# Prologue reordering with split weight semaphores, and a fixed table for spreading the row-max banks over the slots

A Trainium2 kernel in raw Bass, reviewed for correctness before it was run.

## The reference

~~~python
import numpy as np
import jax
import jax.numpy as jnp
def _softmax(x, axis=-1):
    return jax.nn.softmax(x, axis=axis)
def _gelu(x):
    return jax.nn.gelu(x, approximate=True)
def _silu(x):
    return jax.nn.silu(x)
def _sigmoid(x):
    return jax.nn.sigmoid(x)
def _layernorm(x, axis=-1, eps=1e-05):
    m = jnp.mean(x, axis=axis, keepdims=True)
    v = jnp.var(x, axis=axis, keepdims=True)
    return (x - m) / jnp.sqrt(v + eps)
def _scatter_add(tgt, idx, src, axis=0):
    return tgt.at[idx].add(src)
def _segment_sum(src, seg, n):
    return jax.ops.segment_sum(src, seg, n)
kernel_name = 'mk_prb_d1_jaxref_r4_f24f47'
def setup_inputs(seed: int=0):
    np.random.seed(seed)
    _w = jnp.asarray
    def _L0_attn_setup():
        import jax, jax.numpy as jnp
        import numpy as np
        B, T, D, H = (2, 512, 256, 16)
        Dh = D // H
        def _rope(q, k):
            t = q.shape[2]
            dh = q.shape[3]
            inv_freq = 1.0 / 10000.0 ** (jnp.arange(0, dh, 2, dtype=jnp.float32) / dh)
            pos = jnp.arange(t, dtype=jnp.float32)
            freqs = pos[:, None] * inv_freq[None, :]
            sin = jnp.sin(freqs)[None, None]
            cos = jnp.cos(freqs)[None, None]
            def rot(x):
                xe, xo = (x[..., ::2], x[..., 1::2])
                re = xe * cos - xo * sin
                ro = xe * sin + xo * cos
                return jnp.stack([re, ro], axis=-1).reshape(x.shape)
            return (rot(q), rot(k))
        key = jax.random.key(seed)
        k1, k2, k3 = jax.random.split(key, 3)
        s = 1.0 / np.sqrt(D)
        return {'x': jax.random.normal(k1, (B, T, D), dtype=jnp.float32), 'w_qkv': jax.random.normal(k2, (3 * D, D), dtype=jnp.float32) * s, 'b_qkv': jnp.zeros((3 * D,), dtype=jnp.float32), 'w_out': jax.random.normal(k3, (D, D), dtype=jnp.float32) * s, 'b_out': jnp.zeros((D,), dtype=jnp.float32)}
    _L0_attn_in = _L0_attn_setup()
    def _L0_ffn_setup():
        import jax, jax.numpy as jnp
        import numpy as np
        B, S, IN, OUT, E, R = (8, 1024, 256, 256, 8, 8)
        LORA_ALPHA = 16
        SCALING = LORA_ALPHA / R
        key = jax.random.key(seed)
        k = jax.random.split(key, 6)
        x = jax.random.normal(k[0], (B, S, IN), dtype=jnp.float32)
        base_w = jax.random.normal(k[1], (OUT, IN), dtype=jnp.float32) * 0.02
        base_b = jnp.zeros((OUT,), dtype=jnp.float32)
        lora_A = jax.random.normal(k[2], (IN, R), dtype=jnp.float32) * 0.02
        lora_B = jax.random.normal(k[3], (E, R, OUT), dtype=jnp.float32) * 0.02
        router_w = jax.random.normal(k[4], (E, IN), dtype=jnp.float32) * 0.02
        router_b = jnp.zeros((E,), dtype=jnp.float32)
        return {'x': x, 'base_w': base_w, 'base_b': base_b, 'lora_A': lora_A, 'lora_B': lora_B, 'router_w': router_w, 'router_b': router_b}
    _L0_ffn_in = _L0_ffn_setup()
    _d = {'L0_attn_x': _L0_attn_in['x'], 'L0_attn_w_qkv': _L0_attn_in['w_qkv'], 'L0_attn_b_qkv': _L0_attn_in['b_qkv'], 'L0_attn_w_out': _L0_attn_in['w_out'], 'L0_attn_b_out': _L0_attn_in['b_out'], 'L0_ffn_base_w': _L0_ffn_in['base_w'], 'L0_ffn_base_b': _L0_ffn_in['base_b'], 'L0_ffn_lora_A': _L0_ffn_in['lora_A'], 'L0_ffn_lora_B': _L0_ffn_in['lora_B'], 'L0_ffn_router_w': _L0_ffn_in['router_w'], 'L0_ffn_router_b': _L0_ffn_in['router_b']}
    _x0 = _d['L0_attn_x']
    _d['L0_attn_x'] = jax.random.normal(jax.random.fold_in(jax.random.key(seed), 1), (16, 1024, 256), dtype=_x0.dtype)
    del _x0
    return _d
def reference(L0_attn_x, L0_attn_w_qkv, L0_attn_b_qkv, L0_attn_w_out, L0_attn_b_out, L0_ffn_base_w, L0_ffn_base_b, L0_ffn_lora_A, L0_ffn_lora_B, L0_ffn_router_w, L0_ffn_router_b):
    def _L0_attn_ref(x, w_qkv, b_qkv, w_out, b_out):
        import jax, jax.numpy as jnp
        import numpy as np
        B, T, D, H = (2, 512, 256, 16)
        Dh = D // H
        def _rope(q, k):
            t = q.shape[2]
            dh = q.shape[3]
            inv_freq = 1.0 / 10000.0 ** (jnp.arange(0, dh, 2, dtype=jnp.float32) / dh)
            pos = jnp.arange(t, dtype=jnp.float32)
            freqs = pos[:, None] * inv_freq[None, :]
            sin = jnp.sin(freqs)[None, None]
            cos = jnp.cos(freqs)[None, None]
            def rot(x):
                xe, xo = (x[..., ::2], x[..., 1::2])
                re = xe * cos - xo * sin
                ro = xe * sin + xo * cos
                return jnp.stack([re, ro], axis=-1).reshape(x.shape)
            return (rot(q), rot(k))
        b, t, d = x.shape
        qkv = x @ w_qkv.T + b_qkv
        q, k, v = jnp.split(qkv, 3, axis=-1)
        q = q.reshape(b, t, H, Dh).transpose(0, 2, 1, 3)
        k = k.reshape(b, t, H, Dh).transpose(0, 2, 1, 3)
        v = v.reshape(b, t, H, Dh).transpose(0, 2, 1, 3)
        q, k = _rope(q, k)
        scores = jnp.einsum('bhtd,bhsd->bhts', q, k) / jnp.sqrt(jnp.float32(Dh))
        causal = jnp.tril(jnp.ones((t, t), dtype=bool))[None, None]
        scores = jnp.where(causal, scores, -jnp.inf)
        probs = jax.nn.softmax(scores, axis=-1)
        out = jnp.einsum('bhts,bhsd->bhtd', probs, v)
        out = out.transpose(0, 2, 1, 3).reshape(b, t, d)
        return out @ w_out.T + b_out
    def _L0_ffn_ref(x, base_w, base_b, lora_A, lora_B, router_w, router_b):
        import jax, jax.numpy as jnp
        import numpy as np
        B, S, IN, OUT, E, R = (8, 1024, 256, 256, 8, 8)
        LORA_ALPHA = 16
        SCALING = LORA_ALPHA / R
        result = jnp.einsum('bsd,od->bso', x, base_w) + base_b
        logits = jnp.einsum('bsd,ed->bse', x, router_w) + router_b
        gating = jax.nn.softmax(logits, axis=-1).astype(jnp.bfloat16)
        mid = jnp.einsum('bsd,dr->bsr', x, lora_A)
        lora_out = jnp.einsum('bsr,erd,bse->bsd', mid, lora_B, gating.astype(jnp.float32))
        return result + lora_out * SCALING
    x = L0_attn_x
    xn = _layernorm(x, axis=-1)
    x = x + _L0_attn_ref(xn, L0_attn_w_qkv, L0_attn_b_qkv, L0_attn_w_out, L0_attn_b_out) + _L0_ffn_ref(xn, L0_ffn_base_w, L0_ffn_base_b, L0_ffn_lora_A, L0_ffn_lora_B, L0_ffn_router_w, L0_ffn_router_b)
    return x
_drawn_inputs = setup_inputs
def setup_inputs(seed=0):
    import zlib
    import numpy as np
    out = dict(_drawn_inputs(seed))
    spreads = {'L0_attn_b_qkv': (0.0, 0.1),
     'L0_attn_b_out': (0.0, 0.1),
     'L0_ffn_base_b': (0.0, 0.1),
     'L0_ffn_router_b': (0.0, 0.8)}
    factors = {'L0_ffn_lora_A': 4.522, 'L0_ffn_lora_B': 4.584, 'L0_ffn_router_w': 8.0}
    for name, (base, spread) in spreads.items():
        noise = np.random.default_rng([zlib.crc32(name.encode()), seed]).standard_normal(out[name].shape)
        drawn = base * np.exp(spread * noise) if base else spread * noise
        out[name] = jnp.asarray(drawn.astype(out[name].dtype))
    for name, factor in factors.items():
        out[name] = (out[name] * factor).astype(out[name].dtype)
    return out
~~~

## The kernel before

This version passed the check below.

Parts that the change does not touch are left out, as marked.

~~~python
from contextlib import ExitStack
import concourse.bass as bass
from concourse import mybir
B, T, D, H, DH = 16, 1024, 256, 16, 16
E, R = 8, 8
SCALING = 2.0
EPS = 1e-5
SCORE_SCALE = DH ** -0.5
P = 128
BLK = T // P
KD = D // P
HALF = T // 2
QH = 4
QUADS = H // QH
VC = DH + 1
NML = R + E
PARTS = 3
STACK = 6 * DH
STACK_DMAS = 6
MROWS = STACK + PARTS
Q_PART_ROW, K_PART_ROW = (2, 1, 0), (0, 1, 2)
MASKED = -1e30
REGIONS = []
PV_UNITS = []
# ... lines 25 to 29 left out
NREG = len(REGIONS)
SLOTS = NREG * QUADS
MASK_REGIONS = [r for r, (kind, half, j, _) in enumerate(REGIONS) if j >= 4 * half]
EXP_RING, MAX_RING, PT_RING, LAG = 3, 3, 12, 3
PV_AT = [(u[3][-1] + LAG) % NREG for u in PV_UNITS]
HALF_END = [max(u[3][-1] for u in PV_UNITS if u[0] == h) for h in range(2)]
MAX_BANKS = []
for _i in range(BLK):
    _c0 = min(_i + 1, 4) * P
    _n = min(QH, HALF // _c0)
    MAX_BANKS += [(_i, 0, 0, _c0, list(range(a, a + _n))) for a in range(0, QH, _n)]
    if _i >= 4:
        _c1 = (_i - 3) * P
        _n = min(QH, HALF // _c1)
        MAX_BANKS += [(_i, 1, HALF, _c1, list(range(a, a + _n))) for a in range(0, QH, _n)]
NMAX = len(MAX_BANKS)
MT_SLOT = 13
assert 2 * NREG % PT_RING == 0 and 2 * NREG % EXP_RING == 0
UNIT = ((18, 21), (27, 28), (34, 35), (41, 42))
T_AT = (5, 8, 10, 12)
TASKS = sorted(
    [(2, "stack3", 3)]
    + [(s, "load_ln", c) for c, s in enumerate((0, 0, 5, 8))] + [(s, "stats", c) for c, s in enumerate((2, 4, 7, 9))]
    + [(s, "norm", c) for c, s in enumerate((4, 7, 9, 11))] + [(s, "T", c) for c, s in enumerate(T_AT)]
    + [(14 + c, "O", c) for c in range(4)] + [(15 + c, "store", c) for c in range(4)] + [(28, "load_x", 0)]
    + [(UNIT[u // 2][u % 2], "QK", u) for u in range(8)]
    + [(e, "rotated", u) for u, (_, e) in enumerate(UNIT)] + [(e + 2, "part0", u) for u, (_, e) in enumerate(UNIT)]
    + [(e + 2, "left0", u) for u, (_, e) in enumerate(UNIT)] + [(e + 4, "part1", u) for u, (_, e) in enumerate(UNIT)]
    + [(e + 4, "left1", u) for u, (_, e) in enumerate(UNIT)] + [(e + 5, "write", u) for u, (_, e) in enumerate(UNIT)]
    + [(s, "V", i) for i, s in enumerate((23, 26, 32, 33, 39, 50, 51, 52))]
    + [(48, "stack", 0), (50, "stack", 1), (58, "stack", 2)]
    + [(53, "gate_logits", 0), (54, "gate_exp", 0), (56, "gates", 0), (58, "GT", 0)] + [(49 + 2 * c, "bias", c) for c in range(4)]
    + [(s, "F", c) for c, s in enumerate((60, 63, 68, 69))]
)
LOAD = {"O": (0.9, 0.7), "stats": (0.0, 1.0), "norm": (0.0, 0.5), "T": (0.9, 0.0), "QK": (1.8, 1.4), "V": (1.0, 0.6),
        "gates": (0.0, 1.2), "gate_logits": (0.0, 0.3), "GT": (0.9, 0.0), "F": (2.6, 0.7)}
PV_LOAD = {"A": 1.8, "B": 1.9, "C": 1.0}
MAX_WINDOWS = [(0, 13), (13, 31), (31, 49), (53, 67)]
def spread_max():
    load = [[0.5, 0.9 if s % NREG == 6 else 0.0] for s in range(SLOTS)]
    for s, k, _ in TASKS:
        for n in range(2):
            load[s][n] += LOAD.get(k, (0.0, 0.0))[n]
    for g in range(QUADS):
        for _, k, _, regions in PV_UNITS:
            load[g * NREG + (regions[-1] + LAG) % NREG][0] += PV_LOAD[k]
    table = [(s // NREG, range(0)) for s in range(SLOTS)]
    for g, (start, end) in enumerate(MAX_WINDOWS):
        count = [0] * SLOTS
        for _ in range(NMAX):
            s = min(range(start, end), key=lambda n: (max(load[n][0] + 0.28, load[n][1] + 0.62) - max(load[n]), max(load[n])))
            count[s] += 1
            load[s][0] += 0.28
            load[s][1] += 0.62
        for s in range(start, end):
            table[s] = (g, range(sum(count[:s]), sum(count[:s + 1])))
    return table
MAX_AT = spread_max()
BANK_KINDS = ("O", "T", "QK", "V", "GT", "F", "MT")
MTS = [(18 * g + MT_SLOT, "MT", g) for g in range(QUADS)]
BANK_ORDER = [(k, i) for s, k, i in sorted(TASKS + MTS, key=lambda x: (x[0], x[1] == "MT")) if k in BANK_KINDS]
NBANK = len(BANK_ORDER)
PERIOD0_ORDER = [x for x in BANK_ORDER if x[0] != "O"]
LAST_ORDER = [x for x in BANK_ORDER if x[0] == "O" or x in [("MT", g) for g in range(QUADS - 1)]]
FIRST_ORDER = [("T", c) for c in range(4)] + [("QK", u) for u in range(8)] + [("V", i) for i in range(BLK)]
FIRST_ORDER += [("GT", 0)] + [("F", c) for c in range(4)] + [("MT", -1)]
NFIRST = len(FIRST_ORDER)
END_BASE = NFIRST - 4 + NBANK * (B - 1) + len(LAST_ORDER)
def attention_ffn_block(nc, x_in, wqk_in, bqk_in, wv_in, bv_in, base_in, wout_in, lora_in, bo_in, bb_in, cos_in, sin_in, out):
    f32, bf16 = mybir.dt.float32, mybir.dt.bfloat16
    ALU, ACT, AX = mybir.AluOpType, mybir.ActivationFunctionType, mybir.AxisListType.X
    x_blocks = x_in.rearrange("b (n p) d -> b p n d", p=P)
    out_blocks = out.rearrange("b (n p) d -> b p n d", p=P)
    parts_dram = [nc.dram_tensor(f"parts{n}_dram", (2, H, PARTS, DH, T), bf16, kind="Internal").ap() for n in range(2)]
    rsum_dram = nc.dram_tensor("rsum_dram", (2, QH, HALF), f32, kind="Internal").ap()
    with ExitStack() as ctx:
        def sb(name, shape, dt=f32):
            return ctx.enter_context(nc.sbuf_tensor(name, shape, dt))
        def sem(name):
            return ctx.enter_context(nc.semaphore(name))
# ... lines 110 to 150 left out
        oev = sb("oev", [P, 2, HALF])
        su = sb("su", [QH * BLK, P])
        su_inv = sb("su_inv", [QH * BLK, P])
        oc = sb("oc", [P, 2, T])
        sc = sb("sc", [P, T])
        exp_ps = [ctx.enter_context(nc.psum_tensor(f"exp_ps{n}", [P, HALF], f32)) for n in range(EXP_RING)]
        max_ps = [ctx.enter_context(nc.psum_tensor(f"max_ps{n}", [P, HALF], f32)) for n in range(MAX_RING)]
        pv_ps = ctx.enter_context(nc.psum_tensor("pv_ps", [P, HALF], f32))
        misc = ctx.enter_context(nc.psum_tensor("misc", [P, HALF], f32))
        weights_landed = sem("weights_landed")
        ident_ready = sem("ident_ready")
        consts_ready = sem("consts_ready")
        bias_ready = sem("bias_ready")
        pool_steps = sem("pool_steps")
        x_landed = [sem(f"x_landed{n}") for n in range(2)]
        mv_ready = sem("mv_ready")
        stat_steps = sem("stat_steps")
        rstd_steps = sem("rstd_steps")
        xn_ready = sem("xn_ready")
# ... lines 170 to 199 left out
        NHALF = 2 * NREG
        DIAG = 2 * len(MASK_REGIONS)
        def misc_count(b, kind, idx):
            if b is None:
                return FIRST_ORDER.index((kind, idx))
# ... lines 205 to 210 left out
        def is_zero(v):
            return isinstance(v, int) and v == 0
        def wait_alone(eng, semaphore, count):
            if not isinstance(count, int):
                count = eng.to_reg(count)
# ... lines 216 to 242 left out
        def _(sp):
# ... lines 244 to 247 left out
            def load_ln(bn, c):
                if not (is_zero(bn) and c < 2):
                    wait_alone(sp, xn_ready, bn * 4 + c - 1)
                sp.dma_start(x_ln[c % 2][:], x_blocks[bn][:, 2 * c:2 * c + 2, :]).then_inc(ln_landed[c % 2], 16)
            def store(n, bp, par, c):
                wait_alone(sp, misc_drained, n + 1)
                sp.dma_start(out_blocks[bp][:, 2 * c:2 * c + 2, :], x[par][:, 2 * c:2 * c + 2, :]).then_inc(stored, 16)
            def write_parts(bn, par, u):
                qk, half = u // 2, u % 2
                wait_alone(sp, rot_steps, bn * 16 + u * 4 + 4)
                dst = parts_dram[par][qk].rearrange("h p (d e) t -> p h d e t", e=2)[:, :, :, :, half * HALF:(half + 1) * HALF]
                for n in range(PARTS):
                    row = (Q_PART_ROW, K_PART_ROW)[qk][n]
                    sp.dma_start(dst[row], parts[:, n]).then_inc(parts_landed, 16)
            def load_stack(bn, par, g):
                wait_alone(sp, parts_landed, (bn + 1) * 16 * 4 * PARTS)
                if not is_zero(bn):
                    wait_alone(sp, scored, bn * (2 * SLOTS) - 2 * SLOTS + NHALF * (g + 1))
                for st, qk in ((qs[g], 0), (ks[g], 1)):
                    src = parts_dram[par][qk, g * QH:(g + 1) * QH].rearrange("h p r t -> (p r) h t")
                    for row, first_part, last_part in ((0, 0, PARTS), (3 * DH, 1 - qk, PARTS - qk), (5 * DH, 2 - 2 * qk, 3 - 2 * qk)):
                        sp.dma_start(st[row:row + (last_part - first_part) * DH, :, :], src[first_part * DH:last_part * DH]).then_inc(stack_landed[g], 16)
            def max_rows(bt, g):
                wait_alone(sp, mrow_ready, bt * QUADS + g + 1)
                for c in range(PARTS):
                    sp.dma_start(qs[g][STACK + c:STACK + c + 1, :, :], mrow[:, c, :]).then_inc(rows_landed[g], 16)
            def half_out(b, g, half):
                hh = g // 2
                if half == 0 and g % 2 == 0:
                    if not (is_zero(b) and hh == 0):
                        if not is_zero(b):
                            wait_alone(sp, misc_filled, misc_count(b, "O", 3) + 1)
                wait_alone(sp, evacuated, b * 8 + g * 2 + half + 1)
                if half == 0 and not (is_zero(b) and g == 0):
                    wait_alone(sp, recip_ready, b * QUADS + g)
                for a in range(QH):
                    row = (g % 2 * QH + a) * DH
                    sp.dma_start(oc[row:row + DH, hh, half * HALF:(half + 1) * HALF], oev[32 * a:32 * a + DH, half, :]).then_inc(halves_landed[half], 16)
                sp.dma_start(su[half * QH * BLK // 2:(half + 1) * QH * BLK // 2, :],
                             oev[DH:P:32, half, :]).then_inc(halves_landed[half], 16)
            def sums_out(b, g):
                q = b * QUADS + g
                wait_alone(sp, recip_ready, q + 1)
                if not (is_zero(b) and g == 0):
                    wait_alone(sp, sc_landed, q * 32)
                sp.dma_start(rsum_dram.rearrange("f a (c t) -> (f a c) t", t=P), su_inv[:, :]).then_inc(rsum_landed, 16)
                wait_alone(sp, rsum_landed, (q + 1) * 16)
                if g % 2 == 0 and not (is_zero(b) and g == 0):
                    wait_alone(sp, attn_ready, b * 2 + g // 2)
                row = g % 2 * QH * DH
                for half in range(2):
                    sp.dma_start(sc[row:row + QH * DH, half * HALF:(half + 1) * HALF],
                                 rsum_dram[half].unsqueeze(1).broadcast_to([QH, DH, HALF])).then_inc(sc_landed, 16)
            def first():
                load_ln(0, 0)
                load_ln(0, 1)
                for dst, src in ((wqk, wqk_in), (bqk, bqk_in), (cos, cos_in), (sin, sin_in), (wv, wv_in), (base, base_in),
                                 (wout, wout_in), (lora, lora_in), (bv, bv_in), (bo, bo_in), (bb, bb_in)):
                    sp.dma_start(dst[:], src).then_inc(weights_landed, 16)
                load_ln(0, 2)
                load_ln(0, 3)
                load_x(0, 0)
                load_x(1, 1)
                for u in range(4):
                    write_parts(0, 0, u)
                for g in range(3):
                    load_stack(0, 0, g)
                max_rows(0, 0)
            def period(b, par):
                for s in range(SLOTS):
                    g, r = divmod(s, NREG)
# ... lines 319 to 334 left out
                            load_stack(b + 1, 1 - par, idx)
                        elif kind == "load_ln":
                            load_ln(b + 1, idx)
                        elif kind == "load_x" and not is_zero(b):
                            load_x(b + 1, 1 - par)
                        elif kind == "store":
                            store(misc_count(b, "O", idx), b - 1, 1 - par, idx)
                        elif kind == "write":
                            write_parts(b + 1, 1 - par, idx)
                    if r == MT_SLOT and has_next(b, g):
                        if g < QUADS - 1:
                            max_rows(b, g + 1)
                        else:
                            max_rows(b + 1, 0)
            def end():
                half_out(B - 1, QUADS - 1, 1)
                sums_out(B - 1, QUADS - 1)
                for c in range(4):
                    store(END_BASE + c, B - 1, 1, c)
                wait_alone(sp, stored, 64 * B)
                wait_alone(sp, rsum_landed, 16 * QUADS * B)
                wait_alone(sp, parts_landed, 16 * 4 * PARTS * B)
            run_periods(sp, first, period, end)
        @block.tensor
        def _(pe):
            def bank_free(n):
                if not is_zero(n):
                    pe.wait_ge(misc_drained, n)
            def nothing():
                pass
            def transposes(bn, c):
                bank_free(misc_of(bn, "T", c))
                pe.wait_ge(xn_ready, bn * 4 + c + 1)
                for k in range(KD):
                    for m in range(2):
                        last = nc.tensor.transpose(misc[:, k * 256 + m * P:k * 256 + (m + 1) * P], xn[c % 2][:, m, k * P:(k + 1) * P], identf[:])
                last.then_inc(misc_filled, 1)
            def project_qk(bn, u, between=nothing):
                bank_free(misc_of(bn, "QK", u))
                tile_, half = 2 * (u // 4) + u % 2, u // 2 % 2
# ... lines 375 to 378 left out
                last.then_inc(misc_filled, 1)
            def project_v(bn, i):
                bank_free(misc_of(bn, "V", i))
                for k in range(KD):
                    last = nc.tensor.matmul(misc[:, 0:D + NML], xnT[:, k, i * P:(i + 1) * P], wv[:, k, :], start=(k == 0), stop=(k == KD - 1))
                last.then_inc(misc_filled, 1)
            def transpose_gates(bn):
                bank_free(misc_of(bn, "GT", 0))
                pe.wait_ge(gate_steps, bn * 6 + 6)
                for c in range(BLK // 2):
                    last = nc.tensor.transpose(misc[:, c * P:(c + 1) * P], gm[:, 2 * c:2 * c + 2, :, :].rearrange("p n e r -> p (n e r)"), identf[:])
                last.then_inc(misc_filled, 1)
            def ffn(bn, c, between=nothing):
                bank_free(misc_of(bn, "F", c))
                for m in range(2):
# ... lines 394 to 430 left out
            def score_bank(b, g, r, a):
# ... lines 432 to 435 left out
                if at_quad == 0:
                    pe.wait_ge(rows_landed[g], (b + 1) * 48)
                if not (isinstance(n, int) and n < EXP_RING):
                    pe.wait_ge(exped, n - EXP_RING + 1)
                ps = exp_ps[at_quad % EXP_RING]
                if kind == "A":
# ... lines 442 to 450 left out
            def pv_unit(b, par, g, unit):
                half, kind, j, regions = unit
                q0 = b * (2 * SLOTS) + g * NHALF
                if regions[0] == 0 and g == 0:
                    pe.wait_ge(v_ready, b * BLK + BLK)
                pe.wait_ge(exped, q0 + 2 * regions[-1] + 2)
                if j >= 4 * half:
                    pe.wait_ge(masked, (b * QUADS + g) * DIAG + 2 * MASK_REGIONS.index(regions[-1]) + 2)
                if j == 0 and not (is_zero(b) and g == 0 and half == 0):
                    pe.wait_ge(evacuated, (b * QUADS + g) * 2 + half)
                for h in range(QH):
                    if kind == "C":
# ... lines 463 to 470 left out
                    if kind != "C" or h % 2 == 1:
                        last.then_inc(pv_done, 1)
            def late_pv(b, par, s):
                g, r = divmod(s - LAG, NREG)
                for unit in PV_UNITS:
                    if unit[3][-1] == r:
                        pv_unit(b, par, g, unit)
            def first():
                pe.wait_ge(ident_ready, 1)
                pe.wait_ge(weights_landed, 16 * 11)
                for c in range(4):
                    transposes(0, c)
                for u in range(8):
                    project_qk(0, u)
                for i in range(BLK):
                    project_v(0, i)
                transpose_gates(0)
                for c in range(4):
                    ffn(0, c)
                pe.wait_ge(consts_ready, 1)
                for m in range(NMAX):
                    max_bank(0, 0, m)
                transpose_max(misc_count(None, "MT", -1), 0)
            def period(b, par):
                for s in range(SLOTS):
                    g, r = divmod(s, NREG)
                    banks = iter(max_banks(b, s))
                    def one_max():
                        for m in banks:
                            max_bank(*next_quad(b, MAX_AT[s][0]), m)
# ... lines 501 to 516 left out
                            project_qk(b + 1, idx, one_max)
                        elif kind == "V":
                            project_v(b + 1, idx)
                        elif kind == "GT":
                            transpose_gates(b + 1)
                        elif kind == "F":
                            ffn(b + 1, idx, one_max)
                    for m in banks:
                        max_bank(*next_quad(b, MAX_AT[s][0]), m)
                    if r == MT_SLOT and has_next(b, g):
                        transpose_max(misc_count(b, "MT", g), b * QUADS + g + 1)
            def end():
                for s in range(LAG):
                    late_pv(B - 1, 1, SLOTS + s)
                for c in range(4):
                    out_product(END_BASE + c, B - 1, c)
            run_periods(pe, first, period, end)
        @block.scalar
        def _(act):
            def drain_misc(dst, n):
                act.wait_ge(misc_filled, n + 1)
                nc.scalar.activation(dst, misc[:, :] if len(dst.shape) == 2 else misc[:, :].rearrange("p (a n) -> p a n", a=dst.shape[1]), ACT.Copy).then_inc(misc_drained, 1)
            def transposed_rows(bn, c):
                drain_misc(xnT[:, :, c * 256:(c + 1) * 256], misc_of(bn, "T", c))
            def transposed_gates(bn):
                drain_misc(gmT[:, :, :], misc_of(bn, "GT", 0))
            def part(bn, u, n):
                if n == 0 and not (is_zero(bn) and u == 0):
                    act.wait_ge(parts_landed, (bn * 4 + u) * 16 * PARTS)
                act.wait_ge(rot_steps, bn * 16 + u * 4 + (2 if n == 0 else 3))
                nc.scalar.activation(parts[:, n, :, :], rot[:, 2 * n:2 * n + 2, :], ACT.Copy).then_inc(cast_steps, 1)
            def gate_exps(bn):
                act.wait_ge(gate_steps, bn * 6 + 2)
                nc.scalar.activation(gexp[:], glog[:], ACT.Exp).then_inc(gate_exp, 1)
# ... lines 551 to 557 left out
            def evacuate(b, g, half):
                act.wait_ge(pv_done, b * (2 * SLOTS) + g * NHALF + 2 * HALF_END[half] + 2)
                if not (is_zero(b) and g == 0):
                    act.wait_ge(halves_landed[half], (b * QUADS + g) * 80)
                nc.scalar.activation(oev[:, half, :], pv_ps[:, :], ACT.Copy).then_inc(evacuated, 1)
            def first():
                for c in range(4):
                    transposed_rows(0, c)
                for u in range(4):
                    part(0, u, 0)
                    part(0, u, 1)
                gate_exps(0)
                transposed_gates(0)
            def period(b, par):
                for s in range(SLOTS):
                    g, r = divmod(s, NREG)
                    for a in range(2):
                        exp_bank(b, g, r, a)
                    if r == LAG + HALF_END[0] + 1:
                        evacuate(b, g, 0)
                    if r == LAG:
                        if g > 0:
# ... lines 580 to 582 left out
                    for kind, idx in tasks_at(b, s):
# ... lines 584 to 591 left out
                        elif kind == "gate_exp":
                            gate_exps(b + 1)
            def end():
                evacuate(B - 1, QUADS - 1, 1)
            run_periods(act, first, period, end)
        @block.vector
        def _(dve):
            def statistics(bn, c):
                dve.wait_ge(ln_landed[c % 2], bn * 32 + (c // 2) * 16 + 16)
                for m in range(2):
                    last = nc.vector.bn_stats(bst[:, 2 * c + m, :], x_ln[c % 2][:, m, :])
                last.then_inc(stat_steps, 1)
                wait_alone(dve, stat_steps, bn * 4 + c + 1)
                for i in (2 * c, 2 * c + 1):
                    last = nc.vector.bn_aggr(mv[:, i, :], bst[:, i, :])
                last.then_inc(mv_ready, 1)
            def normalise(bn, c):
                dve.wait_ge(rstd_steps, bn * 8 + c * 2 + 2)
                if not (is_zero(bn) and c < 2):
                    n = misc_of(bn, "T", c - 2) if c >= 2 else misc_of(bn - 1, "F", 3)
                    dve.wait_ge(misc_filled, n + 1)
                for m in range(2):
                    i = 2 * c + m
                    last = nc.vector.tensor_scalar(xn[c % 2][:, m, :], x_ln[c % 2][:, m, :], mv[:, i, 0:1], rstd[:, i:i + 1], ALU.subtract, ALU.mult)
                last.then_inc(xn_ready, 1)
            def rotate(bn, u):
                unit, eo, half, tile_ = u // 2, u % 2, u // 2 % 2, 2 * (u // 4) + u % 2
                dve.wait_ge(misc_filled, misc_of(bn, "QK", u) + 1)
                if eo == 0 and not (is_zero(bn) and unit == 0):
                    dve.wait_ge(rot_steps, bn * 16 + unit * 4)
                cols = slice(half * HALF, (half + 1) * HALF)
                for dst, table, at_end in ((0 + eo, (cos, sin)[eo], False), (2 + eo, (sin, cos)[eo], True)):
# ... lines 624 to 640 left out
            def gates(bn):
# ... lines 642 to 646 left out
                nc.vector.tensor_tensor(gate[:], gexp[:], gmax[:].unsqueeze(2).broadcast_to([P, BLK, E]), ALU.mult).then_inc(gate_steps, 1)
                dve.wait_ge(gate_steps, bn * 6 + 5)
                for i in range(BLK):
                    last = nc.vector.scalar_tensor_tensor(gm[:, i], gate[:, i].unsqueeze(2).broadcast_to([P, E, R]), SCALING,
                                                          ml[:, i, 0:R].unsqueeze(1).broadcast_to([P, E, R]), ALU.mult, ALU.mult)
                last.then_inc(gate_steps, 1)
            def add_ffn(bn, par, c):
                dve.wait_ge(misc_filled, misc_of(bn, "F", c) + 1)
                dve.wait_ge(xb_ready, bn * 4 + c + 1)
                rows = x[par][:, 2 * c:2 * c + 2, :]
                nc.vector.tensor_tensor(rows, misc[:, :].rearrange("p (n d) -> p n d", n=2), rows, ALU.add).then_inc(misc_drained, 1)
            def add_attention(n, bp, par, c):
                dve.wait_ge(misc_filled, n + 1)
                rows = x[par][:, 2 * c:2 * c + 2, :]
                nc.vector.tensor_tensor(rows, misc[:, :].rearrange("p (n d) -> p n d", n=2), rows, ALU.add).then_inc(misc_drained, 1)
            def reduce_bank(bt, g, m):
                i, c, _, w, heads = MAX_BANKS[m]
                q = bt * QUADS + g
                dve.wait_ge(max_scored, q * NMAX + m + 1)
                if m == 0 and not is_zero(q):
                    dve.wait_ge(rmax_ready, q)
                nc.vector.tensor_reduce(pmax[:, heads[0]:heads[-1] + 1, i, c], max_ps[m % MAX_RING][:, 0:len(heads) * w].rearrange("p (h w) -> p h w", w=w),
                                        AX, ALU.max).then_inc(max_reduced, 1)
            def row_max(bt, g):
                q = bt * QUADS + g
                dve.wait_ge(max_reduced, (q + 1) * NMAX)
                nc.vector.tensor_tensor(rmax[:], pmax[:, :, :, 0], pmax[:, :, :, 1], ALU.max).then_inc(rmax_ready, 1)
            def max_parts(n, bt, g):
                q = bt * QUADS + g
                dve.wait_ge(misc_filled, n + 1)
                if not is_zero(q):
                    dve.wait_ge(rows_landed[(g - 1) % QUADS], (bt + 1) * 48 if g > 0 else bt * 48)
                neg = misc[0:QH * BLK, 0:P]
                nc.vector.tensor_scalar(mrow[:, 0, :], neg, -1.0, None, ALU.mult).then_inc(quad_steps, 1)
                dve.wait_ge(quad_steps, q * 2 + 1)
                nc.vector.scalar_tensor_tensor(mres[:], neg, -1.0, mrow[:, 0, :], ALU.mult, ALU.subtract).then_inc(misc_drained, 1)
                dve.wait_ge(misc_drained, n + 1)
                nc.vector.tensor_copy(mrow[:, 1, :], mres[:]).then_inc(quad_steps, 1)
                dve.wait_ge(quad_steps, q * 2 + 2)
                nc.vector.tensor_tensor(mrow[:, 2, :], mres[:], mrow[:, 1, :], ALU.subtract).then_inc(mrow_ready, 1)
            def invert_sums(b, g):
                q = b * QUADS + g
                for half in range(2):
                    dve.wait_ge(halves_landed[half], (q + 1) * 80)
                if not (is_zero(b) and g == 0):
                    dve.wait_ge(rsum_landed, q * 16)
                nc.vector.reciprocal(su_inv[:], su[:]).then_inc(recip_ready, 1)
            def first():
                nc.vector.memset(pv_ps[:], 0.0)
                nc.vector.memset(pmax[:], -3e38)
                for n in range(2):
                    nc.vector.memset(v_aug[n][:, :, :, DH:VC], 1.0)
                for g in range(QUADS):
                    last = nc.vector.memset(ks[g][STACK:MROWS, :, :], 1.0)
                last.then_inc(consts_ready, 1)
                dve.wait_ge(weights_landed, 16 * 11)
                for c in range(4):
                    statistics(0, c)
                    normalise(0, c)
                for u in range(8):
                    rotate(0, u)
                for i in range(BLK):
                    values(0, 0, i)
                gate_logits(0)
                gates(0)
                for c in range(4):
                    add_ffn(0, 0, c)
                for m in range(NMAX):
                    reduce_bank(0, 0, m)
                row_max(0, 0)
                max_parts(misc_count(None, "MT", -1), 0, 0)
            def period(b, par):
                for s in range(SLOTS):
                    g, r = divmod(s, NREG)
                    banks = max_banks(b, s)
                    first_banks = max_before_misc(b, s)
# ... lines 723 to 734 left out
                            values(b + 1, 1 - par, idx)
                        elif kind == "gate_logits":
                            gate_logits(b + 1)
                        elif kind == "gates":
                            gates(b + 1)
                        elif kind == "F":
                            add_ffn(b + 1, 1 - par, idx)
                    for m in banks[first_banks:]:
                        reduce_bank(*next_quad(b, MAX_AT[s][0]), m)
                    if banks and banks[-1] == NMAX - 1:
                        row_max(*next_quad(b, MAX_AT[s][0]))
                    if r == 6:
                        if g > 0:
                            invert_sums(b, g - 1)
                        elif not is_zero(b):
                            invert_sums(b - 1, QUADS - 1)
                    if r == MT_SLOT and has_next(b, g):
                        max_parts(misc_count(b, "MT", g), *next_quad(b, g))
            def end():
                invert_sums(B - 1, QUADS - 1)
                for c in range(4):
                    add_attention(END_BASE + c, B - 1, 1, c)
            run_periods(dve, first, period, end)
        @block.gpsimd
        def _(pool):
            def inverse_deviation(bn, c):
                blocks = slice(2 * c, 2 * c + 2)
                wait_alone(pool, mv_ready, bn * 4 + c + 1)
                nc.gpsimd.tensor_scalar(veps[:, blocks], mv[:, blocks, 1], EPS, None, ALU.add).then_inc(rstd_steps, 1)
                pool.wait_ge(rstd_steps, bn * 8 + c * 2 + 1)
                nc.gpsimd.tensor_tensor(rstd[:, blocks], veps[:, blocks], minus_half[:, blocks], ALU.pow).then_inc(rstd_steps, 1)
            def add_biases(bn, par, c):
                pool.wait_ge(x_landed[par], bn * 8 + (8 if par else 16))
                for i in (2 * c, 2 * c + 1):
                    last = nc.gpsimd.tensor_tensor(x[par][:, i, :], x[par][:, i, :], bo[:], ALU.add)
                last.then_inc(xb_ready, 1)
            def rotated(bn, u):
                pool.wait_ge(rot_in, bn * 8 + u * 2 + 2)
                pool.wait_ge(misc_drained, misc_of(bn, "QK", 2 * u + 1) + 1)
                nc.gpsimd.tensor_tensor(rot[:, 0, :], rot[:, 0, :], rot[:, 1, :], ALU.subtract).then_inc(rot_steps, 1)
                pool.wait_ge(rot_steps, bn * 16 + u * 4 + 1)
                nc.gpsimd.tensor_tensor(rot[:, 1, :], rot[:, 2, :], rot[:, 3, :], ALU.add).then_inc(rot_steps, 1)
                pool.wait_ge(rot_steps, bn * 16 + u * 4 + 2)
            def left_over(bn, u, n):
                pool.wait_ge(cast_steps, bn * 8 + u * 2 + n + 1)
                for e in range(2):
                    dst = rot[:, 2 + e, :] if n == 0 else parts[:, 2, e, :]
                    last = nc.gpsimd.tensor_tensor(dst, rot[:, 2 * n + e, :], parts[:, n, e, :], ALU.subtract)
                last.then_inc(rot_steps, 1)
            def mask_bank(b, g, r, a):
                wait_alone(pool, exped, b * (2 * SLOTS) + g * NHALF + 2 * r + a + 1)
                tile_ = pt[(2 * r + a) % PT_RING]
                if REGIONS[r][0] == "A":
# ... lines 788 to 794 left out
            def scale_heads(b, hh):
                pool.wait_ge(sc_landed, (b * QUADS + 2 * hh + 2) * 32)
                for n in range(2):
                    for half in range(2):
                        pool.wait_ge(halves_landed[half], (b * QUADS + 2 * hh + 2) * 80)
                    cols = slice(n * HALF, (n + 1) * HALF)
                    last = nc.gpsimd.tensor_tensor(oc[:, hh, cols], oc[:, hh, cols], sc[:, cols], ALU.mult)
                last.then_inc(attn_ready, 1)
            def first():
                nc.gpsimd.memset(minus_half[:], -0.5)
                nc.gpsimd.memset(identf[:], 0.0)
                nc.gpsimd.memset(identb[:], 0.0)
                nc.gpsimd.memset(maskb[:], 0.0).then_inc(pool_steps, 1)
                pool.wait_ge(pool_steps, 1)
                for m in (identf, identb):
                    nc.gpsimd.affine_select(out=m[:], in_=m[:], compare_op=ALU.not_equal, fill=1.0, base=0, pattern=[[-1, P]], channel_multiplier=1)
                nc.gpsimd.affine_select(out=maskb[:], in_=maskb[:], compare_op=ALU.is_ge, fill=MASKED, base=0, pattern=[[-1, P]],
                                        channel_multiplier=1).then_inc(ident_ready, 1)
                pool.wait_ge(weights_landed, 16 * 11)
                nc.gpsimd.tensor_tensor(bo[:], bo[:], bb[:], ALU.add).then_inc(bias_ready, 1)
                pool.wait_ge(bias_ready, 1)
                for c in range(4):
                    inverse_deviation(0, c)
                for c in range(4):
                    add_biases(0, 0, c)
                for u in range(4):
                    rotated(0, u)
                    left_over(0, u, 0)
                    left_over(0, u, 1)
            def period(b, par):
                for s in range(SLOTS):
                    g, r = divmod(s, NREG)
# ... lines 827 to 833 left out
                    for kind, idx in tasks_at(b, s):
# ... lines 835 to 842 left out
                        elif kind == "left1":
                            left_over(b + 1, idx, 1)
            def end():
                scale_heads(B - 1, 1)
            run_periods(pool, first, period, end)
_INS = ["x_in", "wqk_in", "bqk_in", "wv_in", "bv_in", "base_in", "wout_in", "lora_in", "bo_in", "bb_in", "cos_in", "sin_in"]
def kernel(**inputs):
# ... lines 850 to 859 left out
    angle = np.tile(inv_freq, H)[:, None] * np.arange(T, dtype=np.float32)[None, :]
# ... lines 861 to 879 left out
    for name in _INS:
        a = np.ascontiguousarray(arrays[name])
        given[f"{name}_dram"] = a
        args.append(nc.dram_tensor(f"{name}_dram", a.shape, mybir.dt.from_np(a.dtype), kind="ExternalInput").ap())
    args.append(nc.dram_tensor("out_dram", (B, T, D), mybir.dt.float32, kind="ExternalOutput").ap())
# ... lines 885 to 888 left out
~~~

## The change

The prologue for batch 0 should start sooner. The layer norm and its transposes no longer wait for the weights, the QK weights get their own semaphore and are loaded first, and V projections are interleaved with the QK units so that the rotation chain overlaps other work. Two of the four memsets of ones in `ks` move from VectorE to GpSimd. In the steady state, the computed spread of row-max banks becomes a fixed table `MAX_COUNTS`, and the max transpose for the next batch's first quad moves from slot 67 to slot 68 through `MT_AT`.

~~~diff
--- before.py
+++ after.py
@@ -42,9 +42,8 @@
         _c1 = (_i - 3) * P
         _n = min(QH, HALF // _c1)
         MAX_BANKS += [(_i, 1, HALF, _c1, list(range(a, a + _n))) for a in range(0, QH, _n)]
 NMAX = len(MAX_BANKS)
-MT_SLOT = 13
 assert 2 * NREG % PT_RING == 0 and 2 * NREG % EXP_RING == 0
 UNIT = ((18, 21), (27, 28), (34, 35), (41, 42))
 T_AT = (5, 8, 10, 12)
 TASKS = sorted(
@@ -60,40 +59,29 @@
     + [(48, "stack", 0), (50, "stack", 1), (58, "stack", 2)]
     + [(53, "gate_logits", 0), (54, "gate_exp", 0), (56, "gates", 0), (58, "GT", 0)] + [(49 + 2 * c, "bias", c) for c in range(4)]
     + [(s, "F", c) for c, s in enumerate((60, 63, 68, 69))]
 )
-LOAD = {"O": (0.9, 0.7), "stats": (0.0, 1.0), "norm": (0.0, 0.5), "T": (0.9, 0.0), "QK": (1.8, 1.4), "V": (1.0, 0.6),
-        "gates": (0.0, 1.2), "gate_logits": (0.0, 0.3), "GT": (0.9, 0.0), "F": (2.6, 0.7)}
-PV_LOAD = {"A": 1.8, "B": 1.9, "C": 1.0}
-MAX_WINDOWS = [(0, 13), (13, 31), (31, 49), (53, 67)]
-def spread_max():
-    load = [[0.5, 0.9 if s % NREG == 6 else 0.0] for s in range(SLOTS)]
-    for s, k, _ in TASKS:
-        for n in range(2):
-            load[s][n] += LOAD.get(k, (0.0, 0.0))[n]
-    for g in range(QUADS):
-        for _, k, _, regions in PV_UNITS:
-            load[g * NREG + (regions[-1] + LAG) % NREG][0] += PV_LOAD[k]
-    table = [(s // NREG, range(0)) for s in range(SLOTS)]
-    for g, (start, end) in enumerate(MAX_WINDOWS):
-        count = [0] * SLOTS
-        for _ in range(NMAX):
-            s = min(range(start, end), key=lambda n: (max(load[n][0] + 0.28, load[n][1] + 0.62) - max(load[n]), max(load[n])))
-            count[s] += 1
-            load[s][0] += 0.28
-            load[s][1] += 0.62
-        for s in range(start, end):
-            table[s] = (g, range(sum(count[:s]), sum(count[:s + 1])))
-    return table
-MAX_AT = spread_max()
+MAX_COUNTS = (
+    1, 6, 1, 1, 2, 4, 4, 0, 4, 2, 4, 5, 4, 3, 2, 0, 2, 0,
+    2, 3, 4, 2, 3, 2, 3, 4, 2, 0, 2, 3, 1, 4, 2, 0, 2, 0,
+    1, 3, 4, 2, 4, 2, 0, 4, 1, 4, 1, 3, 1, 0, 0, 0, 0, 0,
+    0, 7, 0, 1, 8, 1, 1, 4, 1, 1, 1, 6, 1, 6, 0, 0, 0, 0,
+)
+MT_AT = (13, 31, 49, 68)
+assert sum(MAX_COUNTS) == QUADS * NMAX and all(sum(MAX_COUNTS[:s]) == (g + 1) * NMAX for g, s in enumerate(MT_AT))
+MAX_AT = []
+for _s, _n in enumerate(MAX_COUNTS):
+    _g, _m = divmod(sum(MAX_COUNTS[:_s]), NMAX)
+    MAX_AT.append((min(_g, QUADS - 1), range(_m, _m + _n) if _n else range(0)))
 BANK_KINDS = ("O", "T", "QK", "V", "GT", "F", "MT")
-MTS = [(18 * g + MT_SLOT, "MT", g) for g in range(QUADS)]
+MTS = [(s, "MT", g) for g, s in enumerate(MT_AT)]
 BANK_ORDER = [(k, i) for s, k, i in sorted(TASKS + MTS, key=lambda x: (x[0], x[1] == "MT")) if k in BANK_KINDS]
 NBANK = len(BANK_ORDER)
 PERIOD0_ORDER = [x for x in BANK_ORDER if x[0] != "O"]
 LAST_ORDER = [x for x in BANK_ORDER if x[0] == "O" or x in [("MT", g) for g in range(QUADS - 1)]]
-FIRST_ORDER = [("T", c) for c in range(4)] + [("QK", u) for u in range(8)] + [("V", i) for i in range(BLK)]
-FIRST_ORDER += [("GT", 0)] + [("F", c) for c in range(4)] + [("MT", -1)]
+FIRST_ORDER = [("T", c) for c in range(4)] + [("QK", 0), ("QK", 1), ("V", 0), ("V", 1), ("V", 2), ("QK", 2), ("QK", 3)]
+FIRST_ORDER += [("V", i) for i in (3, 4, 5)] + [("QK", 4), ("QK", 5), ("V", 6), ("V", 7), ("GT", 0), ("QK", 6), ("QK", 7)]
+FIRST_ORDER += [("F", c) for c in range(4)] + [("MT", -1)]
 NFIRST = len(FIRST_ORDER)
 END_BASE = NFIRST - 4 + NBANK * (B - 1) + len(LAST_ORDER)
 def attention_ffn_block(nc, x_in, wqk_in, bqk_in, wv_in, bv_in, base_in, wout_in, lora_in, bo_in, bb_in, cos_in, sin_in, out):
     f32, bf16 = mybir.dt.float32, mybir.dt.bfloat16
@@ -156,8 +144,9 @@
         exp_ps = [ctx.enter_context(nc.psum_tensor(f"exp_ps{n}", [P, HALF], f32)) for n in range(EXP_RING)]
         max_ps = [ctx.enter_context(nc.psum_tensor(f"max_ps{n}", [P, HALF], f32)) for n in range(MAX_RING)]
         pv_ps = ctx.enter_context(nc.psum_tensor("pv_ps", [P, HALF], f32))
         misc = ctx.enter_context(nc.psum_tensor("misc", [P, HALF], f32))
+        qk_weights_landed = sem("qk_weights_landed")
         weights_landed = sem("weights_landed")
         ident_ready = sem("ident_ready")
         consts_ready = sem("consts_ready")
         bias_ready = sem("bias_ready")
@@ -300,13 +289,14 @@
                                  rsum_dram[half].unsqueeze(1).broadcast_to([QH, DH, HALF])).then_inc(sc_landed, 16)
             def first():
                 load_ln(0, 0)
                 load_ln(0, 1)
-                for dst, src in ((wqk, wqk_in), (bqk, bqk_in), (cos, cos_in), (sin, sin_in), (wv, wv_in), (base, base_in),
-                                 (wout, wout_in), (lora, lora_in), (bv, bv_in), (bo, bo_in), (bb, bb_in)):
-                    sp.dma_start(dst[:], src).then_inc(weights_landed, 16)
+                for dst, src in ((wqk, wqk_in), (bqk, bqk_in), (cos, cos_in), (sin, sin_in)):
+                    sp.dma_start(dst[:], src).then_inc(qk_weights_landed, 16)
                 load_ln(0, 2)
                 load_ln(0, 3)
+                for dst, src in ((wv, wv_in), (bv, bv_in), (bo, bo_in), (bb, bb_in), (base, base_in), (lora, lora_in), (wout, wout_in)):
+                    sp.dma_start(dst[:], src).then_inc(weights_landed, 16)
                 load_x(0, 0)
                 load_x(1, 1)
                 for u in range(4):
                     write_parts(0, 0, u)
@@ -340,13 +330,10 @@
                         elif kind == "store":
                             store(misc_count(b, "O", idx), b - 1, 1 - par, idx)
                         elif kind == "write":
                             write_parts(b + 1, 1 - par, idx)
-                    if r == MT_SLOT and has_next(b, g):
-                        if g < QUADS - 1:
-                            max_rows(b, g + 1)
-                        else:
-                            max_rows(b + 1, 0)
+                    if s in MT_AT and has_next(b, MT_AT.index(s)):
+                        max_rows(*next_quad(b, MT_AT.index(s)))
             def end():
                 half_out(B - 1, QUADS - 1, 1)
                 sums_out(B - 1, QUADS - 1)
                 for c in range(4):
@@ -476,19 +463,25 @@
                     if unit[3][-1] == r:
                         pv_unit(b, par, g, unit)
             def first():
                 pe.wait_ge(ident_ready, 1)
-                pe.wait_ge(weights_landed, 16 * 11)
-                for c in range(4):
-                    transposes(0, c)
-                for u in range(8):
-                    project_qk(0, u)
-                for i in range(BLK):
-                    project_v(0, i)
-                transpose_gates(0)
-                for c in range(4):
-                    ffn(0, c)
+                for kind, idx in FIRST_ORDER[:-1]:
+                    if kind == "T":
+                        transposes(0, idx)
+                    elif kind == "QK":
+                        if idx == 0:
+                            pe.wait_ge(qk_weights_landed, 16 * 4)
+                        project_qk(0, idx)
+                    elif kind == "V":
+                        if idx == 0:
+                            pe.wait_ge(weights_landed, 16 * 7)
+                        project_v(0, idx)
+                    elif kind == "GT":
+                        transpose_gates(0)
+                    else:
+                        ffn(0, idx)
                 pe.wait_ge(consts_ready, 1)
+                pe.wait_ge(pool_steps, 2)
                 for m in range(NMAX):
                     max_bank(0, 0, m)
                 transpose_max(misc_count(None, "MT", -1), 0)
             def period(b, par):
@@ -522,10 +515,10 @@
                         elif kind == "F":
                             ffn(b + 1, idx, one_max)
                     for m in banks:
                         max_bank(*next_quad(b, MAX_AT[s][0]), m)
-                    if r == MT_SLOT and has_next(b, g):
-                        transpose_max(misc_count(b, "MT", g), b * QUADS + g + 1)
+                    if s in MT_AT and has_next(b, MT_AT.index(s)):
+                        transpose_max(misc_count(b, "MT", MT_AT.index(s)), b * QUADS + MT_AT.index(s) + 1)
             def end():
                 for s in range(LAG):
                     late_pv(B - 1, 1, SLOTS + s)
                 for c in range(4):
@@ -563,12 +556,13 @@
             def first():
                 for c in range(4):
                     transposed_rows(0, c)
                 for u in range(4):
+                    if u == 3:
+                        gate_exps(0)
+                        transposed_gates(0)
                     part(0, u, 0)
                     part(0, u, 1)
-                gate_exps(0)
-                transposed_gates(0)
             def period(b, par):
                 for s in range(SLOTS):
                     g, r = divmod(s, NREG)
                     for a in range(2):
@@ -695,23 +689,27 @@
                 nc.vector.memset(pv_ps[:], 0.0)
                 nc.vector.memset(pmax[:], -3e38)
                 for n in range(2):
                     nc.vector.memset(v_aug[n][:, :, :, DH:VC], 1.0)
-                for g in range(QUADS):
+                for g in (0, 3):
                     last = nc.vector.memset(ks[g][STACK:MROWS, :, :], 1.0)
                 last.then_inc(consts_ready, 1)
-                dve.wait_ge(weights_landed, 16 * 11)
                 for c in range(4):
                     statistics(0, c)
                     normalise(0, c)
-                for u in range(8):
-                    rotate(0, u)
-                for i in range(BLK):
-                    values(0, 0, i)
-                gate_logits(0)
-                gates(0)
-                for c in range(4):
-                    add_ffn(0, 0, c)
+                dve.wait_ge(qk_weights_landed, 16 * 4)
+                for kind, idx in FIRST_ORDER:
+                    if kind == "QK":
+                        rotate(0, idx)
+                    elif kind == "V":
+                        if idx == 0:
+                            dve.wait_ge(weights_landed, 16 * 7)
+                        values(0, 0, idx)
+                        if idx == BLK - 1:
+                            gate_logits(0)
+                            gates(0)
+                    elif kind == "F":
+                        add_ffn(0, 0, idx)
                 for m in range(NMAX):
                     reduce_bank(0, 0, m)
                 row_max(0, 0)
                 max_parts(misc_count(None, "MT", -1), 0, 0)
@@ -740,17 +738,17 @@
                         elif kind == "F":
                             add_ffn(b + 1, 1 - par, idx)
                     for m in banks[first_banks:]:
                         reduce_bank(*next_quad(b, MAX_AT[s][0]), m)
-                    if banks and banks[-1] == NMAX - 1:
+                    if NMAX - 1 in banks:
                         row_max(*next_quad(b, MAX_AT[s][0]))
                     if r == 6:
                         if g > 0:
                             invert_sums(b, g - 1)
                         elif not is_zero(b):
                             invert_sums(b - 1, QUADS - 1)
-                    if r == MT_SLOT and has_next(b, g):
-                        max_parts(misc_count(b, "MT", g), *next_quad(b, g))
+                    if s in MT_AT and has_next(b, MT_AT.index(s)):
+                        max_parts(misc_count(b, "MT", MT_AT.index(s)), *next_quad(b, MT_AT.index(s)))
             def end():
                 invert_sums(B - 1, QUADS - 1)
                 for c in range(4):
                     add_attention(END_BASE + c, B - 1, 1, c)
@@ -809,13 +807,18 @@
                 for m in (identf, identb):
                     nc.gpsimd.affine_select(out=m[:], in_=m[:], compare_op=ALU.not_equal, fill=1.0, base=0, pattern=[[-1, P]], channel_multiplier=1)
                 nc.gpsimd.affine_select(out=maskb[:], in_=maskb[:], compare_op=ALU.is_ge, fill=MASKED, base=0, pattern=[[-1, P]],
                                         channel_multiplier=1).then_inc(ident_ready, 1)
-                pool.wait_ge(weights_landed, 16 * 11)
+                pool.wait_ge(ident_ready, 1)
+                for g in (1, 2):
+                    last = nc.gpsimd.memset(ks[g][STACK:MROWS, :, :], 1.0)
+                last.then_inc(pool_steps, 1)
+                pool.wait_ge(pool_steps, 2)
+                for c in range(4):
+                    inverse_deviation(0, c)
+                pool.wait_ge(weights_landed, 16 * 7)
                 nc.gpsimd.tensor_tensor(bo[:], bo[:], bb[:], ALU.add).then_inc(bias_ready, 1)
                 pool.wait_ge(bias_ready, 1)
-                for c in range(4):
-                    inverse_deviation(0, c)
                 for c in range(4):
                     add_biases(0, 0, c)
                 for u in range(4):
                     rotated(0, u)
~~~

## The check

The check is the build for the chip, then a run in the instruction-level simulator with its race detector on. The run must end, and the outputs must be finite and agree with the reference within bounds. The ways it can end:

A. it passes
B. a data race: two accesses to the same memory (SBUF, PSUM or DRAM) that nothing orders, a PSUM bank conflict among them
C. a semaphore race: a wait that different increments can meet, or an increment or clear that is not ordered with a wait and can change what the wait sees
D. deadlock or hang: instructions wait on each other for ever, whether the build finds the cycle, the simulator stops, or the run times out
E. NaN or inf turns up in an output or on the way
F. wrong values: finite, but they differ from the reference by more than the check allows
G. a read of memory that was never written or still holds another tile's data, or an access out of bounds
H. the build refuses the kernel: no space, an operand or instruction that the hardware rules do not allow, or a check of the builder such as low-precision accumulation
I. the chip stops the program with an error

## The review, before the run

**Max table.** `MAX_BANKS` has 1+2+4+4+5+6+8+8 = 38 entries. `MAX_COUNTS` sums to 38 over slots 0–12, 7+31 over 13–30, 8+30 over 31–48 and 38 over 49–67. Both asserts hold and no slot straddles two quads. Bank 37 falls in slots 12, 30, 48 and 67, so `if NMAX - 1 in banks` runs `row_max` before each `MT_AT` slot. `pmax` reuse is held by `dve.wait_ge(rmax_ready, q)`. `rmax` reuse is held because `max_parts` waits for `misc_filled` before the next `row_max`.

**Stacks.** Banks for (b+1, 0) start at slot 55, after `stack 0` at 48. Quad 3 is loaded at slot 2 and first used at 31.

**MT at slot 68.** `BANK_ORDER` puts MT after F2 of the same slot. PE runs tasks, banks, then `transpose_max`; VectorE runs `add_ffn`, banks, then `max_parts`. The order agrees. SP issues `max_rows` at 68, before the slot-72 score that waits on `rows_landed[0]`. The `mrow` reuse wait is met by the rows sent at slot 49.

**Large slots.** Slot 58 has 8 banks on a ring of 3. PE stalls on VectorE there, but VectorE has no task in that slot that needs later PE work. GT needs `gates` from slot 56, which is earlier on VectorE. QK slots hold 0 or 2 banks; F slots hold 0 or 1.

**Misc bank in the prologue.** `FIRST_ORDER` still has 26 entries: T 0–3, QK0/1 4–5, V0–2 6–8, QK2/3 9–10, V3–5 11–13, QK4/5 14–15, V6/7 16–17, GT 18, QK6/7 19–20, F 21–24, MT 25. PE and VectorE both walk this list, and indices come from `FIRST_ORDER.index`. `bank_free` keeps one fill in flight.

**Prologue deadlock.**
- SP blocks in `load_ln(0, 2)` on `xn_ready` 1. That needs statistics on VectorE and `inverse_deviation` on GpSimd, and neither waits for weights any more.
- `normalise(0, 2)` needs T0, for which PE needs only `ident_ready` and `xn_ready`.
- The seven later weights are issued after `load_ln(0, 3)`, which needs `xn_ready` 2.
- Rotate unit 3 needs `rot_steps` 12. This comes from ScalarE parts 0–2, which precede `gate_exps(0)`.
- GT needs `gates`, which needs `gate_exp`, which needs `part(0, 2, 1)` at `rot_steps` 11. QK4/5 already supplied that chain.
- QK6 waits for ScalarE to drain GT, and ScalarE does so before `part(0, 3, 0)`. There is no cycle.

**Weights.** Four DMAs give 64 on `qk_weights_landed` and seven give 112 on `weights_landed`. Every visible wait asks for the full total, so a partial mix cannot meet one.
- `wqk`, `bqk`, `cos` and `sin` are covered before QK0 on PE and before the loop on VectorE.
- `wv`, `base`, `lora` and `wout` are covered at V0 on PE; `bv` at V0 on VectorE.
- GpSimd waits for 112 before it adds `bo` and `bb`.

**Ones rows.** VectorE sets ks 0 and 3 (`consts_ready`); GpSimd sets ks 1 and 2 (`pool_steps` to 2). PE waits for both before any max or score bank. Stack DMAs write rows 0–95 and the memsets rows 96–98. `pool_steps` 1 is still met only by the `maskb` memset. `minus_half` is ordered by the `pool_steps` waits before `inverse_deviation`.

**Reuse.** `rot` is held by `rot_steps` 4·unit, `parts` by `parts_landed`, `xn` by `misc_filled` of T c−2 and `x_ln` by `xn_ready`. None of these depended on the removed waits. `gmT` is drained before F because QK6 waits for GT's drain.

**Numerics.** The arithmetic is unchanged; only its order moves.

**Least trust.** The omitted helpers deserve the least trust: `max_before_misc`, and the ring wait in `max_bank`, where `m % MAX_RING` restarts each quad with 38 not divisible by 3. The restart is older than this change, and consecutive quads were already back to back at slots 13 and 31. A leftover use of `MT_SLOT` or of the 11-DMA count would also break it, but none is visible.

Chances: A 87%, B 4%, C 1%, D 4%, E 0.5%, F 1%, G 1%, H 1%, I 0.5%.

Forecast: A.

## The result

The version passed the check.

## An earlier try

An earlier version of this change failed with a semaphore race:

~~~text
SemaphoreRace: Pool (I-13357) waits for semaphore $103 consts_ready >= 1, which can be met by DVE (I-10354) (incremented it to 1) and also by Pool (I-13354) (incremented it to 2): on hardware the wait may pass after either.
~~~

From that version to this one:

~~~diff
--- before.py
+++ after.py
@@ -473,19 +473,20 @@
                         project_qk(0, idx)
                     elif kind == "V":
                         if idx == 0:
                             pe.wait_ge(weights_landed, 16 * 7)
                         project_v(0, idx)
                     elif kind == "GT":
                         transpose_gates(0)
                     else:
                         ffn(0, idx)
-                pe.wait_ge(consts_ready, 2)
+                pe.wait_ge(consts_ready, 1)
+                pe.wait_ge(pool_steps, 2)
                 for m in range(NMAX):
                     max_bank(0, 0, m)
                 transpose_max(misc_count(None, "MT", -1), 0)
             def period(b, par):
                 for s in range(SLOTS):
                     g, r = divmod(s, NREG)
                     banks = iter(max_banks(b, s))
                     def one_max():
                         for m in banks:
@@ -804,20 +805,20 @@
                 nc.gpsimd.memset(maskb[:], 0.0).then_inc(pool_steps, 1)
                 pool.wait_ge(pool_steps, 1)
                 for m in (identf, identb):
                     nc.gpsimd.affine_select(out=m[:], in_=m[:], compare_op=ALU.not_equal, fill=1.0, base=0, pattern=[[-1, P]], channel_multiplier=1)
                 nc.gpsimd.affine_select(out=maskb[:], in_=maskb[:], compare_op=ALU.is_ge, fill=MASKED, base=0, pattern=[[-1, P]],
                                         channel_multiplier=1).then_inc(ident_ready, 1)
                 pool.wait_ge(ident_ready, 1)
                 for g in (1, 2):
                     last = nc.gpsimd.memset(ks[g][STACK:MROWS, :, :], 1.0)
-                last.then_inc(consts_ready, 1)
-                pool.wait_ge(consts_ready, 1)
+                last.then_inc(pool_steps, 1)
+                pool.wait_ge(pool_steps, 2)
                 for c in range(4):
                     inverse_deviation(0, c)
                 pool.wait_ge(weights_landed, 16 * 7)
                 nc.gpsimd.tensor_tensor(bo[:], bo[:], bb[:], ALU.add).then_inc(bias_ready, 1)
                 pool.wait_ge(bias_ready, 1)
                 for c in range(4):
                     add_biases(0, 0, c)
                 for u in range(4):
                     rotated(0, u)
~~~

## Which parts matter

Each of these was run through the same check:

- the change without its part at lines 699 to 713 (from `for g in range(QUADS):`) of the kernel before: failed with a data race ("RaceCondition: Single-core race (core 0) / WRITE(ks1) without proper synchronization with prior op WRITE(ks1) which is DVE instruction #6, but this WRITE is only synchronized with DVE instructions through #0. / Prior Instruction I-10355 : DVE Memset out=[dt.bfloat16@ks1_set+393216:[[4096, 3], [1, 4096]]] mode=Const constant=16256 ")

## Why

As far as the printed code shows, the version holds because each piece of work that moved still waits for what it needs. Two failed runs of other versions bear on one of these places, the ones rows. The rest is read from the code.

**The semaphore for the ones rows.** GpSimd now writes rows 96–98 of `ks[1]` and `ks[2]` and ends with `last.then_inc(pool_steps, 1)`. Its own wait is `pool.wait_ge(pool_steps, 2)`. All visible increments of `pool_steps` come from GpSimd: one from the `maskb` memset, one from these memsets.

The earlier try put the second increment on `consts_ready`, which VectorE also raises. GpSimd's `pool.wait_ge(consts_ready, 1)` could then pass on VectorE's increment, before GpSimd's own memsets had finished. The checker refused it with `which can be met by DVE (I-10354) (incremented it to 1) and also by Pool (I-13354) (incremented it to 2)`.

PE now waits for each producer on its own semaphore: `consts_ready` 1 and `pool_steps` 2.

**Who writes which stack.** `for g in (0, 3):` on VectorE and `for g in (1, 2):` on GpSimd are disjoint. With lines 699 to 713 put back, VectorE writes all four. The run then failed with two unordered writes of `ks1`, although both write the same value.

That reversion also restores VectorE's old prologue order and `dve.wait_ge(weights_landed, 16 * 11)`. This is 176 on a semaphore that now receives 7 × 16 = 112. The run stopped at the race, so it says nothing about that wait.

**The layer norm ahead of the weights.** In SP's code `load_ln(0, 2)` waits for `xn_ready` 1 and `load_ln(0, 3)` for 2. The seven later weight DMAs come after both.

On VectorE, statistics and normalise now precede every weight wait. On GpSimd, `inverse_deviation` precedes `pool.wait_ge(weights_landed, 16 * 7)`. Leaving either behind a wait for the 112 on `weights_landed` would close a cycle. SP would hold the seven later weights behind `xn_ready`, and the engine that leads to `xn_ready` would wait for them (not run). A PE wait for the same 112 placed before the transposes would not close this cycle, since `normalise(0, 0)` and `normalise(0, 1)` need no transpose (not run).

**GT before QK6.** In PE's order GT precedes QK6. On VectorE `gates(0)` precedes `rotate(0, 6)`. On ScalarE `gate_exps(0)` and `transposed_gates(0)` now stand before `part(0, 3, 0)`.

In the old ScalarE order, `part(0, 3, 0)` would stand first and wait for `rot_steps` 14. That needs QK6 and QK7. PE would be at GT before them, waiting for gates that need the exponentials behind ScalarE's wait. The cycle has no exit (not run; part of `gates` is left out, but its product reads `gexp`).

**Counts.** Four DMAs give 64 and seven give 112, and every visible wait asks for the full total.

**The table.** The first 38 banks end at slot 12, the next at 30, 48 and 67, each before 13, 31, 49 and 68. A single count moved across such a boundary would trip the assert (not run). At slot 68 the sort places MT after F2, as the engines' code does.

The evidence does not isolate the table, the split weight semaphore or the ScalarE order. It does not show whether the change saves time.

## On a chip

No chip run is shown, so timing and behaviour on silicon stay open. The Trainium skill, under "DMA: Bandwidth & Descriptors", warns that increments of several DMAs in flight on one semaphore can mix; by the code, both weight semaphores are safe from that, because the visible waits ask for the full 64 and 112.

## The review in hindsight

The review was right. The deciding step is under "Ones rows": it named one producer per semaphore, and said that `pool_steps` 1 "is still met only by the `maskb` memset". One producer for each of these semaphores is what the earlier try lacked, and the disjoint split of ks 0 and 3 against ks 1 and 2 is what the reverted run lacked.

The deadlock walk was also sound. It placed the seven weights after `load_ln(0, 3)` and checked that neither VectorE nor GpSimd waits for weights on the way to `xn_ready`. It also put GT's ScalarE work before `part(0, 3, 0)`.

Both recorded failures, in the earlier try and in the reverted version, lie at these ones rows, where part of one engine's initialisation went to a second engine.

## What to carry to other kernels

When part of an initialisation moves to a second engine, give that engine's completion a semaphore which no other engine raises, and let the reader wait on both. Where nothing orders the two engines' increments, a shared count makes a wait for the first increment ambiguous, and here the checker refused it.

Remove the moved writes from the first engine in the same edit. Two unordered writes of the same constant are still a race.
